# A change to a kernel

A Trainium2 kernel in raw Bass. Each change is traced through the code before it is run; then its result is given, and at the end why.

## The inputs

The reference program's inputs, by name, type and shape:

~~~text
L0_attn_x: float32 [1, 4096, 256]
L0_attn_w_in: float32 [512, 256]
L0_attn_b_in: float32 [512]
L0_attn_A: float32 [256, 64]
L0_attn_Bm: float32 [256, 64]
L0_attn_Cm: float32 [256, 64]
L0_attn_Dv: float32 [256]
L0_attn_w_out: float32 [256, 256]
L0_attn_b_out: float32 [256]
L0_attn_g_norm: float32 [256]
L0_ffn_wg: float32 [256, 8]
L0_ffn_w1: float32 [8, 256, 1024]
L0_ffn_b1: float32 [8, 1024]
L0_ffn_w2: float32 [8, 1024, 256]
L0_ffn_b2: float32 [8, 256]
L1_attn_Wq_down: float32 [256, 1024]
L1_attn_Wk_down: float32 [256, 1024]
L1_attn_Wv_down: float32 [256, 1024]
L1_attn_Wq_up_c: float32 [64, 8]
L1_attn_Wq_up_e: float32 [64, 8]
L1_attn_Wk_up_c: float32 [64, 8]
L1_attn_Wk_up_e: float32 [64, 8]
L1_attn_Wv_up: float32 [64, 16]
L1_attn_Wc: float32 [256, 256]
L1_ffn_input_ids: int32 [2, 128]
L1_ffn_gate_w: float32 [16, 256]
L1_ffn_gate_b: float32 [16]
L1_ffn_w13: float32 [16, 256, 256]
L1_ffn_w2: float32 [16, 256, 128]
L1_ffn_w13_s: float32 [256, 256]
L1_ffn_w2_s: float32 [256, 128]
~~~

## The kernel

This version passes the check below. Parts that the changes do not touch are left out, as marked.

~~~python
from contextlib import ExitStack
import concourse.bass as bass
from concourse import mybir
P = 128
ACT = mybir.ActivationFunctionType
ALU = mybir.AluOpType
AX = mybir.AxisListType
F32 = mybir.dt.float32
BF16 = mybir.dt.bfloat16
U32 = mybir.dt.uint32
F32R = mybir.dt.float32r
T = 4096
D = 256
# ... lines 14 to 17 left out
NT = T // P
NPAIR = TP // P
CH = 512
CHUNKS = 16
# ... lines 22 to 26 left out
JR, RR = 16, 8
X_RUNS = ((0, 8), (8, 16), (16, 24), (24, 32), (32, (WARM + LEN) // BX))
HELD = 32
E_MOE = 8
K_MOE = 2
HID = 1024
CAP = K_MOE * ((T + E_MOE - 1) // E_MOE)
# ... lines 34 to 41 left out
    def __init__(self, sem, base=0):
        self.sem, self.base, self.n = sem, base, 0
# ... lines 44 to 47 left out
def project_in(nc, k, a):
    with ExitStack() as ctx:
        sb, sem = k.sbuf(ctx), k.stage_sem
# ... lines 51 to 61 left out
        const_ready, squares, meansq, root, scaled = (sem(n) for n in (
# ... lines 63 to 71 left out
        ps = k.psum
# ... lines 73 to 109 left out
        def _(pool):
# ... lines 111 to 115 left out
            pool.affine_select(out=k.ident[:, :], in_=k.ident[:, :], compare_op=ALU.not_equal, fill=1.0,
                               base=0, pattern=[[-1, P]], channel_multiplier=1).then_inc(const_ready, 1)
# ... lines 118 to 204 left out
        def _(act):
            act.wait_ge(const_ready, 5)
            for c in range(NC):
# ... lines 208 to 215 left out
                act.activation(rms[:, c % 2, :], ps[:, c, :], ACT.Sqrt, bias=k.eps[:, 0:1], scale=1.0 / D).then_inc(root, 1)
# ... lines 217 to 241 left out
def load_x_rows(sp, k, a, blk):
    for j in range(JR):
        sp.dma_start(k.X[RR * j:RR * j + RR, blk % 2, :, j, :].bitcast(F32),
                     a["x_rows"][blk].rearrange("(m j) (r e) -> j r m e", j=JR, r=RR)[j]).then_inc(k.rows_in[blk % 2], 16)
def scan_chunks(nc, k, a):
# ... lines 247 to 254 left out
    with ExitStack() as ctx:
        sb, sem = k.sbuf(ctx), k.stage_sem
# ... lines 257 to 265 left out
        ps = k.psum
# ... lines 267 to 274 left out
        def _(sp):
            loaded = 0
            for blk in range(2, NBX):
# ... lines 278 to 287 left out
                if blk >= 12 and loaded < NG_LN:
# ... lines 289 to 296 left out
                    sp.dma_start(a["outbox"][loaded * 1024:(loaded + 1) * 1024, :].rearrange("(s p) c -> p s c", p=P),
                                 k.zeros[:, :].unsqueeze(1).to_broadcast([P, 8, D])).then_inc(k.outbox_zeroed, 16)
                    loaded += 1
        @block.tensor
        def _(pe):
            def products(t):
                blk, tl = t // BX, t % BX
                if tl == 0:
                    pe.wait_ge(k.rows_in[blk % 2], 16 * JR * (blk // 2 + 1))
                for g in range(G):
                    if t:
                        pe.wait_ge(h_ready, G * (t - 1) + g + 1)
                    for m in (2 * g, 2 * g + 1):
                        half = (m % 2) * JR * CHUNKS
# ... lines 311 to 332 left out
        def _(pool):
            for t in range(1, STEPS):
                for g, (d0, d1) in enumerate(pool_parts):
                    pool.wait_ge(h_ready, G * (t - 1) + g + 1)
                    pool.tensor_tensor(ha[:, d0:d1, :], state(t - 1, d0, d1),
                                       k.A2[:, d0:d1].unsqueeze(2).to_broadcast([P, d1 - d0, CHUNKS]), ALU.mult).then_inc(pool_ha, 1)
        @block.vector
        def _(dve):
            def decay(t):
                dve.wait_ge(h_ready, G * t)
                dve.tensor_tensor(ha[:, POOL_D:P, :], state(t - 1, POOL_D, P),
                                  ps[:, 0, POOL_D:P].unsqueeze(2).to_broadcast([P, P - POOL_D, CHUNKS]), ALU.mult).then_inc(dve_ha, 1)
            def add(t, g):
# ... lines 346 to 350 left out
                dve.tensor_tensor(u(g), u(g), ha[:, GD * g:GD * (g + 1), :], ALU.add).then_inc(u_ready, 1)
# ... lines 352 to 379 left out
            dve.tensor_tensor(diff.rearrange("p (d c) -> p d c", c=CHUNKS - 1), warm[:, :, 1:], state(STEPS - 1, 0, P)[:, :, 0:CHUNKS - 1],
                              ALU.not_equal).then_inc(compared, 1)
            turn_y(NBY - 1)
            dve.wait_ge(compared, 1)
            dve.tensor_reduce(count[:, :], diff, AX.X, ALU.add).then_inc(counted, 1)
# ... lines 385 to 410 left out
def scan_steps(nc, k, a):
    U = 8
    with ExitStack() as ctx:
        sb, sem = k.sbuf(ctx), k.stage_sem
# ... lines 415 to 424 left out
        def _(dve):
            dve.memset(h[:, (U - 1) % 2, :, :], 0.0).then_inc(zeroed, 1)
            dve.wait_ge(zeroed, 1)
            with dve.Fori(0, TP // U) as i:
                base = i * U
                dve.tensor_copy(xs[:, :, :], k.xpT[:, :, bass.ds(base + WARM, U)]).then_inc(x_slab, 1)
                dve.wait_ge(x_slab, i + 1)
                for t in range(U + 1):
                    if t < U:
                        if t > 0:
                            dve.wait_ge(h_ready, base + t)
                        dve.tensor_tensor(ha[:, t % 2, :, :], h[:, (t - 1) % 2, :, :], k.A[:, :, :], ALU.mult).then_inc(ha_ready, 1)
                        dve.wait_ge(ha_ready, base + t + 1)
# ... lines 438 to 441 left out
                    else:
                        dve.wait_ge(h_ready, base + U)
                    if t > 0:
                        for c in range(DH):
                            last = dve.tensor_tensor_reduce(out=junk[:, :], in0=h[:, (t - 1) % 2, c, :], in1=k.csum[:, c, :],
                                                            scale=1.0, scalar=0.0, op0=ALU.mult, op1=ALU.add,
                                                            accum_out=ys[:, c, t - 1:t])
                            last.then_inc(y_ready, 1)
                            dve.wait_ge(y_ready, (base + t - 1) * DH + c + 1)
# ... lines 451 to 467 left out
class Norm:
# ... lines 469 to 471 left out
    def stats(self, dve, g):
        k = self.k
        added, aggregated, _, _, _ = k.ln_sems
        for n in range(g * LNG, (g + 1) * LNG):
            dve.bn_stats(k.stats[:, n, :], k.stream[:, n, :]).then_inc(added, 1)
# ... lines 477 to 486 left out
    def apply(self, dve, g):
        k = self.k
        _, _, root, inv, normed = k.ln_sems
        dve.wait_ge(root, NT // LNG * self.turn + g + 1)
        dve.reciprocal(k.rstd[:, g * LNG:(g + 1) * LNG], k.rstd[:, g * LNG:(g + 1) * LNG]).then_inc(inv, 1)
        dve.wait_ge(inv, NT // LNG * self.turn + g + 1)
# ... lines 493 to 499 left out
def project_out(nc, k, a, fold):
    norm = Norm(k)
    assert CH == LNG * P
    with ExitStack() as ctx:
        sb, sem = k.sbuf(ctx), k.stage_sem
# ... lines 505 to 512 left out
        ps = k.psum
        block = ctx.enter_context(nc.Block())
        @block.sync
        def _(sp):
# ... lines 517 to 520 left out
            for g in range(NG_LN):
                rows = slice(g * LNG // 2, (g + 1) * LNG // 2)
                norm.wait(sp, g)
                sp.dma_start(a["inbox"][0:T, :].rearrange("(i p j) c -> p i (j c)", p=P, j=2)[:, rows, :],
                             k.stream[:, :, :].rearrange("p (i j) c -> p i (j c)", j=2)[:, rows, :]).then_inc(k.rows_out, 16)
        @block.gpsimd
        def _(pool):
            fold["zeros"](pool)
            pool.iota(counts[:, 0:P], pattern=[[1, P]], base=0, channel_multiplier=0).then_inc(counted, 1)
            pool.iota(counts[:, P:P + 2], pattern=[[1, 2]], base=0, channel_multiplier=2).then_inc(counted, 1)
# ... lines 531 to 534 left out
            for g in range(NG_LN):
                pool.wait_ge(k.x_in[g], 16)
                tiles = k.stream[:, g * LNG:(g + 1) * LNG, :]
                pool.tensor_tensor(tiles, tiles, bo[:, :].unsqueeze(1).to_broadcast([P, LNG, D]), ALU.add).then_inc(biased, 1)
        @block.vector
        def _(dve):
# ... lines 541 to 546 left out
            for i in range(NPAIR):
# ... lines 548 to 551 left out
                dve.tensor_tensor(pair, pair, ps[:, i % 4, 0:D].unsqueeze(1).to_broadcast([P, 2, D]), ALU.add).then_inc(added, 1)
# ... lines 553 to 619 left out
def make_indices(nc, k):
    with ExitStack() as loc:
# ... lines 622 to 625 left out
        def _(pool):
            pool.iota(iota_i[:, :], pattern=[[1, 16]], base=0, channel_multiplier=0).then_inc(made, 1)
            pool.memset(k.before[:, :], 1.0).then_inc(tri, 1)
            pool.wait_ge(tri, 1)
            pool.affine_select(out=k.before[:, :], in_=k.before[:, :], compare_op=ALU.is_ge, fill=0.0,
                               base=-1, pattern=[[1, P]], channel_multiplier=-1).then_inc(tri, 1)
# ... lines 632 to 635 left out
def route_tokens(nc, k, a, fold):
    with ExitStack() as ctx:
        sb, sem = k.sbuf(ctx), k.stage_sem
# ... lines 639 to 642 left out
        mask = sb("route_mask", [P, K_MOE, NT, E_MOE])
# ... lines 644 to 653 left out
        at = sb("route_at", [P, 2, NA], U32)
# ... lines 655 to 663 left out
        ps = k.psum
# ... lines 665 to 686 left out
        def _(act):
# ... lines 688 to 690 left out
            for i in range(4):
# ... lines 692 to 697 left out
                for j in range(2):
                    act.activation(who[:, some, 1, :].rearrange("p (i j) q -> p i j q", j=2)[:, :, j, :],
                                   in_tile[:, some, :].rearrange("p (i j) q -> p i j q", j=2)[:, :, j, :], ACT.Copy,
                                   scale=k.in_pair[:, j:j + 1]).then_inc(low_ready, 1)
            fold["scalar"](act)
        @block.vector
        def _(dve):
# ... lines 705 to 720 left out
            masked = sem("route_masked")
            last.then_inc(masked, 1)
            dve.wait_ge(masked, 1)
# ... lines 724 to 756 left out
            for i in range(4):
                some = slice(i * CHUNK, (i + 1) * CHUNK)
                dve.tensor_tensor(in_tile[:, some, :], k.lane[:, 0:NQ].unsqueeze(1).to_broadcast([P, CHUNK, NQ]),
                                  tile_of[:, some].unsqueeze(2).to_broadcast([P, CHUNK, NQ]), ALU.is_equal).then_inc(tiles_ready, 1)
            for i in range(4):
                some = slice(i * CHUNK, (i + 1) * CHUNK)
                dve.tensor_tensor(in_lane[:, some, :], k.lane[:, :].unsqueeze(1).to_broadcast([P, CHUNK, P]),
                                  lane_of[:, some].unsqueeze(2).to_broadcast([P, CHUNK, P]), ALU.is_equal).then_inc(lanes_ready, 1)
# ... lines 765 to 776 left out
def experts(nc, k, a):
    ST = CAP // P
# ... lines 779 to 783 left out
    with ExitStack() as ctx:
        sb, sem = k.sbuf(ctx), k.stage_sem
# ... lines 786 to 797 left out
        x_in = [sem(f"moe_x_in{g}") for g in range(ST // G)]
# ... lines 799 to 802 left out
        ps = k.psum
# ... lines 804 to 890 left out
        def _(dve):
# ... lines 892 to 902 left out
            def body(e, more):
# ... lines 904 to 912 left out
                for u in range(NY):
                    dve.wait_ge(summed, NY * e + u + 1)
                    dve.tensor_tensor(ye[:, 2 * u:2 * u + 2, :], ps[:, 6 + u % 2, :].rearrange("p (s d) -> p s d", s=2),
                                      b2[:, bass.ds(e, 1), :].to_broadcast([P, 2, D]), ALU.add).then_inc(saved, 1)
# ... lines 917 to 923 left out
        def _(pool):
# ... lines 925 to 938 left out
            for e in range(E_MOE):
# ... lines 940 to 944 left out
                if e >= 1:
                    pool.wait_ge(y_out, 16 * ST * e)
# ... lines 947 to 954 left out
            pool.wait_ge(y_out, 16 * ST * E_MOE)
NH = 16
HD = D // NH
HE = HD // 2
LAT = 64
NCH = T // CH
QT = CH // P
# ... lines 962 to 964 left out
MASKED = -1e30
def fold_weights(k, a, ctx):
    sb, sem = k.sbuf(ctx), k.sem
# ... lines 968 to 975 left out
    def load(sp):
# ... lines 977 to 979 left out
        for g in range(2):
            rows = slice(g * LAT, (g + 1) * LAT)
            for w, (c, e) in enumerate(((a["wq_up_c"], a["wq_up_e"]), (a["wk_up_c"], a["wk_up_e"]))):
                sp.dma_start(up[rows, w, g, 0:HE], c).then_inc(up_in, 16)
                sp.dma_start(up[rows, w, g, HE:HD], e).then_inc(up_in, 16)
# ... lines 985 to 1027 left out
def combine_and_project(nc, k, a):
# ... lines 1029 to 1034 left out
    with ExitStack() as ctx:
        sb, sem = k.sbuf(ctx), k.stage_sem
# ... lines 1037 to 1051 left out
        ps = k.psum
        def columns(part, i):
# ... lines 1054 to 1057 left out
        def bank(m, r, rot=0):
# ... lines 1059 to 1099 left out
        def _(pool):
# ... lines 1101 to 1104 left out
            pool.memset(k.v[:, :, :, HD:HD + 1], 1.0).then_inc(v_ones, 1)
# ... lines 1106 to 1111 left out
        def _(pe):
# ... lines 1113 to 1127 left out
            def plain(m):
# ... lines 1129 to 1132 left out
                project(ps[:, bank(m, PLAIN), :], k.wfold, 0, w, slice(c % XR * CH, (c % XR + 1) * CH)).then_inc(projected[PLAIN], 1)
            def rotated(m):
# ... lines 1135 to 1139 left out
                project(ps[:, bank(m, ROT, 1), :], k.wrot, 0, w, cols).then_inc(projected[ROT], 1)
# ... lines 1141 to 1162 left out
        def _(act):
# ... lines 1164 to 1176 left out
            def v_copy(m):
                act.wait_ge(v_done, m + 1)
                act.activation(k.v[:, 2 * m:2 * m + 2, :, 0:HD], ps[:, 6, :].rearrange("p (n e d) -> p n e d", n=2, d=HD), ACT.Copy).then_inc(v_copied, 1)
# ... lines 1180 to 1200 left out
        def _(dve):
            def add(n, c):
# ... lines 1203 to 1206 left out
                dve.scalar_tensor_tensor(k.stream[:, n, :], got[:, n // 2 % (R // 2), c, n % 2 * D:(n % 2 + 1) * D], k.gate[:, c, n:n + 1], k.stream[:, n, :],
                                         ALU.mult, ALU.add).then_inc(added if c else first, 1)
# ... lines 1209 to 1217 left out
            def rope(m):
# ... lines 1219 to 1224 left out
                dve.tensor_tensor(rest[:, m % 2, :], ps[:, bank(m, ROT), :], cos[:, c % 2, :], ALU.mult).then_inc(t1_ready, 1)
                dve.tensor_tensor(t2[:, m % 2, :], ps[:, bank(m, ROT, 1), :], sin[:, c % 2, :], ALU.mult).then_inc(t2_ready, 1)
                dve.wait_ge(t1_ready, m + 1)
                dve.wait_ge(t2_ready, m + 1)
                dve.tensor_tensor(rest[:, m % 2, :], rest[:, m % 2, :], t2[:, m % 2, :], ALU.add).then_inc(rotated, 1)
            def invert(g):
                _, _, root, inv, _ = k.ln_sems
                tiles = slice(g * LNG, (g + 1) * LNG)
                dve.wait_ge(root, NT // LNG * norm.turn + g + 1)
                dve.reciprocal(k.rstd[:, tiles], k.rstd[:, tiles]).then_inc(inv, 1)
                dve.wait_ge(inv, NT // LNG * norm.turn + g + 1)
# ... lines 1236 to 1253 left out
MIDDLE = ((0, 7), (1, 6), (2, 5), (3, 4))
RISING = ((0, 1), (2, 3), (4, 5), (6, 7))
NPH = NH // 2
NSEG = NPH * len(MIDDLE)
SEGMENTS = RISING + (NPH - 2) * MIDDLE + RISING[::-1]
RING_P = 6
GROUP = 1
WIDE_S = 2
RING_S = 2
S_BANKS = WIDE_S * RING_S
RING_ST = 7 - S_BANKS
SROWS = 3 * HD
MROWS = 2
HALF = CH // 2
def attention_units():
    units = [(n, qc, kt) for n in range(NSEG) for qc in SEGMENTS[n] for kt in range(QT * (qc + 1))]
    rows = [(n, x, i, m) for n in range(NSEG) for x, qc in enumerate(SEGMENTS[n])
            for i in range(QT * qc, QT * qc + QT) for m in range(qc + 1)]
    return units, rows
def heads_of_S(s):
    if WIDE_S == 2:
        return s, (0, 1)
    return s // 2, (s % 2,)
def bank_of_S(s, j):
    return 2 * (s % RING_S) + j if WIDE_S == 2 else s % RING_S
def head_of_T(t):
    return (t % 2) if WIDE_S == 2 else 1 - t % 2
# ... lines 1281 to 1287 stand in the diff
    pe, half, act, dve = 0, [0, 0], 0, 0
    st = av = s = turn = 0
    item, consumed, exped, maxed = 0, {}, {}, {}
    av_end, o_copied, folded, landed = {}, 0, {}, {}
    order_pe, order_dve, order_act = [], [], []
    to_act, to_dve = [], []
    def stream(start, j, columns, diag):
        begin = max(start, half[j])
        half[j] = begin + 30 + 0.42 * columns + (110 if diag else 0)
        return half[j] + LATENCY
    while True:
        while to_act or to_dve:
            queues = [(max(q[0][0], t), name) for q, t, name in ((to_act, act, "act"), (to_dve, dve, "dve")) if q]
            start, name = min(queues)
            if start >= pe:
                break
            ready, kind, x, cost = (to_act if name == "act" else to_dve).pop(0)
            end = start + cost
            if name == "act":
                act = end
# ... lines 1308 to 1314 stand in the diff
                else:
                    o_copied = end
            else:
                dve = end
                order_dve.append((kind, x))
                maxed[x] = end
                r, heads = heads_of_S(x)
                n = rows[r][0]
                if r == last_row[n] and heads[-1] == 1:
                    dve += CLOSE
                    order_dve.append(("MFIN", n))
                    folded[n] = dve
        can = []
        if st < n_t and GROUP * av > st // 2 - RING_P and (item < RING_ST or item - RING_ST in consumed):
            n = units[st // 2][0]
            if n in landed:
                ready = max(landed[n], consumed[item - RING_ST] + SEEN if item >= RING_ST else 0)
                can.append((max(pe, ready), act + sum(w[3] for w in to_act), "ST", st))
        last_exp = 2 * GROUP * (av + 1) - 1
        if last_exp < st and last_exp in exped:
            n, qc, kt = units[GROUP * av]
            if kt or not any(w[1] == "OCOPY" for w in to_act):
                ready = max(exped[last_exp], o_copied if kt == 0 else 0) + SEEN
                can.append((max(pe, ready, max(half)), pe + REACT - 300 * (st // 2 - GROUP * av - 2), "AV", av))
        if s < n_s and (s < RING_S or s - RING_S in maxed) and (st == n_t or rows[heads_of_S(s)[0]][0] <= units[st // 2][0] + 2):
            ready = maxed[s - RING_S] + SEEN if s >= RING_S else 0
            can.append((max(pe, ready), dve + sum(w[3] for w in to_dve), "S", s))
        if turn in folded and (item < RING_ST or (item - RING_ST) in consumed):
            ready = max(folded[turn], consumed[item - RING_ST] if item >= RING_ST else 0) + SEEN
            can.append((max(pe, ready), pe - 2000, "MTURN", turn))
        if not can:
            if not to_act and not to_dve:
                if landed and st < n_t and units[st // 2][0] not in landed:
                    raise ValueError("stuck")
                return order_pe, order_act, order_dve, max(pe, act, dve)
            pe = max(pe, min(max(q[0][0], t) for q, t in ((to_act, act), (to_dve, dve)) if q)) + 1
            continue
        soonest = min(c[0] for c in can)
        pending = [max(q[0][0], t) for q, t in ((to_act, act), (to_dve, dve)) if q]
        if pending and min(pending) < soonest:
            pe = max(pe, min(pending) + 1)
            continue
        start, _, kind, x = min((c for c in can if c[0] <= soonest + SOON), key=lambda c: c[1])
# ... lines 1358 to 1364 stand in the diff
            st += 1
        elif kind == "AV":
            pe = start + 60
            for n, qc, kt in units[GROUP * x:GROUP * (x + 1)]:
                pe += 2 * 0.91 * min(HALF, CH - max(0, kt - QT * qc) * P)
            half[:] = [pe, pe]
            av_end[x] = pe + 100
            av += 1
            if kt == QT * qc + QT - 1:
                to_act.append((pe + 300, "OCOPY", (n, SEGMENTS[n].index(qc)), 350))
        elif kind == "S":
            r, heads = heads_of_S(x)
            n, _, i, m = rows[r]
            columns = min(CH, (i + 1) * P - m * CH)
            for j in heads:
                ready = stream(start, j, columns, m == i // QT)
                start = max(start, half[j] - 240) + 60
            pe = start
            to_dve.append((ready, "MAX", x, (60 + len(heads) * columns) / 0.96))
            s += 1
        else:
            pe = max(start, max(half)) + 120
            half[:] = [pe, pe]
            to_act.append((pe + LATENCY, "MCOPY", (x, item), 250))
            item += 1
            turn += 1
        order_pe.append((kind, x))
def attention(nc, k, a):
    units, rows = attention_units()
    plan_pe, plan_act, plan_dve, _ = attention_plan()
    NU = len(units)
    SCALE = HD ** -0.5
    slots, item = {}, 0
    for kind, x in plan_pe:
        if kind == "ST":
            slots["ST", x] = item
            item += 1
# ... lines 1402 to 1407 stand in the diff
    last_row = {n: r for r, (n, x, i, m) in enumerate(rows)}
    s_before = {n: (last_row[n] + 1) * 2 // WIDE_S for n in range(NSEG)}
    chunk_of = {(n, x): 2 * n + x for n in range(NSEG) for x in range(2)}
    last_group = {(n, SEGMENTS[n].index(qc)): u // GROUP for u, (n, qc, kt) in enumerate(units)}
    with ExitStack() as ctx:
        sb, sem = k.sbuf(ctx), k.stage_sem
        q = sb("q_rows", [P, 2, T], F32R)
        kk = sb("k_rows", [P, 2, T], F32R)
        pt = sb("probs_T", [P, RING_P, 2, CH])
        oacc = sb("o_acc", [P, 3, HALF])
        mx = sb("row_max", [P, 4, 2, 2 * QT, NCH])
        m = sb("max_f", [P, 2, 2, 2 * QT])
        nm = sb("neg_max", [P, 2, P], F32R)
        mT = sb("neg_max_T", [32, 2, P], F32R)
# ... lines 1422 to 1430 stand in the diff
        m_out, m_in = sem("at_m_out"), sem("at_m_in")
        o_out, sums_in, inverted, inv_out, o_in, scaled = (sem("at_" + n) for n in (
            "o_out", "sums_in", "inverted", "inv_out", "o_in", "scaled"))
        qk_in = [sem(f"at_qk_in{b}") for b in range(2)]
        first_in = [sem(f"at_first_in{c}") for c in range(4)]
        ps = k.psum
        block = ctx.enter_context(nc.Block())
        def load_first(eng, dst, w, parts, c):
            cols = slice(2 * CH * c, 2 * CH * (c + 1))
            for j in range(2):
                for r, part in enumerate(parts):
                    at = 64 * j + r * HD
                    eng.dma_start(dst[at:at + HD, 0, cols].bitcast(F32),
                                  a["qk_rows"][w, part, j].rearrange("r x t -> (r x) t")[:, cols]).then_inc(first_in[c], 16)
        @block.sync
        def _(sp):
            def load(p):
                b = p % 2
                if p >= 2:
                    sp.wait_ge(st_done, slots["ST", 2 * first_unit[4 * (p - 1)] - 1] + 1)
                for j in range(2):
                    e = 2 * p + j
                    for dst, w, parts in ((q, 0, (HIGH, LOW, HIGH)), (kk, 1, (HIGH, HIGH, LOW))):
                        for r, part in enumerate(parts):
                            at = 64 * j + r * HD
                            sp.dma_start(dst[at:at + HD, b, :].bitcast(F32),
                                         a["qk_rows"][w, part, e].rearrange("r x t -> (r x) t")).then_inc(qk_in[b], 16)
            def maxima(n):
                p, (qa, qb) = n // 4, SEGMENTS[n]
                sp.wait_ge(taken, slots["MTURN", n] + 1)
                sp.dma_start(a["max_parts"][n % 4, :, :], mT[:, n % 2, :].bitcast(F32)).then_inc(m_out, 16)
                sp.wait_ge(m_out, 16 * (n + 1))
                if n:
                    sp.wait_ge(m_in, 32 * n)
                for j in range(2):
                    at = 64 * j + SROWS
                    sp.dma_start(q[at:at + MROWS, p % 2, :].bitcast(F32).rearrange("r (c t) -> r c t", t=CH)[:, qa:qb + 1:qb - qa, :],
                                 a["max_parts"][n % 4, 16 * j:16 * (j + 1), :].rearrange("(s c t) p -> s c (t p)", s=2, c=2)).then_inc(m_in, 16)
            for c in range(4):
                load_first(sp, q, 0, (HIGH, LOW, HIGH), c)
            for b in range(2):
                for j in range(2):
# ... lines 1473 to 1534 stand in the diff
                n, x, i, mm = rows[r]
                p, b = n // 4, n // 4 % 2
                if s == 0 or rows[heads_of_S(s - 1)[0]][0] != n:
                    if p == 0:
                        pe.wait_ge(first_in[n], 16 * 12)
                    elif n % 4 == 0:
                        pe.wait_ge(qk_in[b], 16 * 12 * ((p + 1) // 2))
                if s >= RING_S:
                    pe.wait_ge(maxed, s - RING_S + 1)
                width = min(CH, (i + 1) * P - mm * CH)
                diag = mm == i // QT
                for j in heads:
                    at = slice(64 * j, 64 * j + SROWS)
# ... lines 1548 to 1557 stand in the diff
                n, qc, kt = units[u]
                b = n // 4 % 2
                at_item = slots["ST", t]
                if t == 0:
                    pe.wait_ge(ones_in, 64)
                if t == 2 * first_unit[n]:
                    pe.wait_ge(m_in, 32 * (n + 1))
                if at_item >= RING_ST:
# ... lines 1566 to 1584 stand in the diff
                    for j in range(2):
                        for half in range(2):
                            lo = max(0, max(0, kt - QT * qc) * P - HALF * half)
                            if lo < HALF:
                                at = 32 * (2 * j + half)
                                last = pe.matmul(ps[at:at + HD + 1, 7, lo:HALF], k.v[:, kt, 2 * (n // 4) + j, :],
                                                 pt[:, u % RING_P, j, HALF * half + lo:HALF * (half + 1)],
                                                 start=(kt == 0), stop=(kt == QT * qc + 1 + 2 * half))
                last.then_inc(av_done, 1)
            def turn(n):
                at_item = slots["MTURN", n]
                pe.wait_ge(m_ready, n + 1)
                if at_item >= RING_ST:
                    pe.wait_ge(taken, at_item + 1 - RING_ST)
                pe.transpose(ps[:, S_BANKS + at_item % RING_ST, 0:P], nm[:, n % 2, :].bitcast(F32), k.ident[:, :]).then_inc(st_done, 1)
# ... lines 1600 to 1609 left out
        def _(act):
            for c in range(4):
                load_first(act, kk, 1, (HIGH, HIGH, LOW), c)
            for kind, x in plan_act:
                if kind == "EXP":
                    t, at_item = x
                    u, j = t // 2, head_of_T(t)
                    n, qc, kt = units[u]
                    o = max(0, kt - QT * qc) * P
                    act.wait_ge(st_done, at_item + 1)
                    if u >= RING_P:
                        act.wait_ge(av_done, (u - RING_P) // GROUP + 1)
                    act.activation(pt[:, u % RING_P, j, o:CH], ps[:, S_BANKS + at_item % RING_ST, o:CH], ACT.Exp, scale=SCALE).then_inc(taken, 1)
                elif kind == "MCOPY":
                    n, at_item = x
                    act.wait_ge(st_done, at_item + 1)
                    if n >= 2:
                        act.wait_ge(m_out, 16 * (n - 1))
                    act.activation(mT[:, n % 2, :], ps[0:32, S_BANKS + at_item % RING_ST, 0:P], ACT.Copy).then_inc(taken, 1)
                else:
                    c = chunk_of[x]
                    act.wait_ge(av_done, last_group[x] + 1)
                    if c >= 3:
                        act.wait_ge(o_out, 16 * (c - 2))
                    act.activation(oacc[:, c % 3, :], ps[:, 7, 0:HALF], ACT.Copy).then_inc(o_copied, 1)
        @block.vector
        def _(dve):
            dve.memset(nm[:, :, :].bitcast(F32), 0.0).then_inc(cleared, 1)
            dve.memset(ps[:, 7, :], 0.0).then_inc(cleared, 1)
            dve.wait_ge(cleared, 2)
            def invert(n):
                dve.wait_ge(sums_in, 16 * (n + 1))
                if n >= 2:
                    dve.wait_ge(inv_out, 16 * (n - 1))
                dve.reciprocal(rcp[:, n % 2, :], sums[:, n % 2, :]).then_inc(inverted, 1)
            def finish(n):
                now = m[:, n % 2, :, :]
                high, low = (nm[:, n % 2, 0:32].rearrange("p (j s x) -> p j s x", j=2, s=2)[:, :, part, :] for part in (HIGH, LOW))
                dve.wait_ge(maxed, s_before[n])
                if n >= 2:
                    dve.wait_ge(taken, slots["MTURN", n - 2] + 1)
                for x, qc in enumerate(SEGMENTS[n]):
                    here = slice(QT * x, QT * (x + 1))
                    dve.tensor_reduce(now[:, :, here], mx[:, n % 4, :, here, 0:qc + 1], AX.X, ALU.max).then_inc(m_step, 1)
                dve.wait_ge(m_step, 3 * n + 2)
                dve.tensor_scalar(high, now, -1.0, None, ALU.mult).then_inc(m_step, 1)
                dve.wait_ge(m_step, 3 * n + 3)
                dve.scalar_tensor_tensor(low, now, -1.0, high.bitcast(F32), ALU.mult, ALU.subtract).then_inc(m_ready, 1)
            for kind, x in plan_dve:
                if kind == "MAX":
                    r, heads = heads_of_S(x)
                    n, c, i, mm = rows[r]
                    width = min(CH, (i + 1) * P - mm * CH)
                    dve.wait_ge(s_done, x + 1)
                    banks = slice(bank_of_S(x, heads[0]), bank_of_S(x, heads[-1]) + 1)
                    dve.tensor_reduce(mx[:, n % 4, heads[0]:heads[-1] + 1, QT * c + i % QT, mm], ps[:, banks, 0:width], AX.X, ALU.max).then_inc(maxed, 1)
                else:
                    finish(x)
                    if x >= 3:
                        invert(x - 3)
            for n in range(NSEG - 3, NSEG):
                invert(n)
def project_attention(nc, k, a, xT):
    norm = Norm(k)
    PAIRS_LN = LNG // 2
    with ExitStack() as ctx:
        sb, sem = k.sbuf(ctx), k.stage_sem
# ... lines 1677 to 1679 left out
        ps = k.psum
# ... lines 1681 to 1724 left out
        def _(dve):
# ... lines 1726 to 1731 left out
            for n in range(NT):
                dve.wait_ge(projected, n + 1)
                dve.tensor_tensor(k.stream[:, n, :], k.stream[:, n, :], ps[:, 4 + n % 4, 0:D], ALU.add).then_inc(added, 1)
# ... lines 1735 to 1745 left out
NE = 16
# ... lines 1747 to 1750 left out
def weigh_experts(nc, k, a, xT):
    with ExitStack() as ctx:
        sb, sem = k.sbuf(ctx), k.stage_sem
# ... lines 1754 to 1764 left out
        mask = sb("mask_b", [P, NT, NE])
        total = sb("total_b", [P, NT])
        loaded, logits, scored, step = (sem("we_" + n) for n in ("loaded", "logits", "scored", "step"))
        ps = k.psum
# ... lines 1769 to 1774 left out
        def _(pe):
# ... lines 1776 to 1784 left out
            for n in range(NT):
                pe.wait_ge(l_copied, n // QT + 1)
# ... lines 1787 to 1824 left out
def swiglu_experts(nc, k, a, xT, out):
# ... lines 1826 to 1828 left out
    with ExitStack() as ctx:
        sb, sem = k.sbuf(ctx), k.stage_sem
# ... lines 1831 to 1839 left out
        ps = k.psum
        block = ctx.enter_context(nc.Block())
        def units(eng, first, step):
# ... lines 1843 to 1854 left out
        def _(sp):
# ... lines 1856 to 1862 left out
            for c in range(NCH):
                norm.wait(sp, c)
                tiles = slice(c * QT // 2, (c + 1) * QT // 2)
                sp.dma_start(out.rearrange("(i p j) c -> p i (j c)", p=P, j=2)[:, tiles, :],
                             k.stream[:, :, :].rearrange("p (i j) c -> p i (j c)", j=2)[:, tiles, :]).then_inc(stored, 16)
# ... lines 1868 to 1974 left out
def build_program(nc, a, out):
    with ExitStack() as ctx:
        k = Parts()
        k.passing = []
        def stage_sem(name):
            k.passing.append(nc.alloc_semaphore(name=name))
            return k.passing[-1]
        k.stage_sem = stage_sem
        k.sem = lambda name: nc.alloc_semaphore(name=name)
        k.sbuf = lambda c: (lambda name, shape, dt=F32: c.enter_context(nc.sbuf_tensor(name, shape, dt)))
        sb = k.sbuf(ctx)
        k.psum = ctx.enter_context(nc.psum_tensor("psum", [P, 8, CH], F32))
        k.stream = sb("stream", [P, NT, D])
# ... lines 1988 to 1994 left out
        k.ln_sems = [k.sem("ln_" + n) for n in ("stats", "aggregated", "root", "inv", "normed")]
# ... lines 1996 to 1999 left out
        k.before = sb("before", [P, P])
# ... lines 2001 to 2011 left out
def build_attention(nc, k, a, out):
    with ExitStack() as ctx:
        sb = k.sbuf(ctx)
        a["qk_rows"] = nc.dram_tensor("qk_rows", [2, 2, NH, 2, HE, T], F32).ap()
        a["max_parts"] = nc.dram_tensor("max_parts", [4, 32, P], F32).ap()
        a["o_raw"] = nc.dram_tensor("o_raw", [NSEG, 2, P, HALF], F32).ap()
        a["o_inv"] = nc.dram_tensor("o_inv", [NSEG, 2 * QT * HALF], F32).ap()
# ... lines 2019 to 2024 left out
        k.attnT = sb("attn_T", [P, DH, T])
# ... lines 2026 to 2032 left out
def build_scan(nc, k, a):
    with ExitStack() as scan:
# ... lines 2035 to 2040 left out
        k.rows_in = [k.stage_sem(f"x_rows_in{i}") for i in range(2)]
# ... lines 2042 to 2089 left out
def rope_tables():
    import numpy as np
    inv = (np.float32(1.0) / np.float32(10000.0) ** (np.arange(0, HE, 2, dtype=np.float32) / np.float32(HE))).astype(np.float32)
# ... lines 2093 to 2109 left out
~~~

## The check

Each version is built for the chip and then run in the instruction-level simulator with its race detector on. The run must end, and the outputs must be finite and agree with the reference within bounds. A version can fail by a data race, a semaphore race, a deadlock, NaN or inf, wrong values, a read of memory that it has not written, or a refusal by the build. The simulator fills memory that was never written with NaN and refuses most reads of bytes that still belong to an earlier tile.

## Change 1, to the kernel above

~~~diff
--- before.py
+++ after.py
@@ -1281,7 +1281,7 @@
 def attention_plan():
     units, rows = attention_units()
     SEEN, SOON = 80, 100
-    LATENCY, LANDED, CLOSE, REACT = 270, 6000, 900, 1000
+    LATENCY, LANDED, CLOSE, REACT, SELECT = 270, 6000, 900, 1000, 700
     last_row = {n: r for r, (n, x, i, m) in enumerate(rows)}
     n_s = len(rows) * 2 // WIDE_S
     n_t = len(units) * 2
@@ -1308,7 +1308,8 @@
                 order_act.append((kind, x))
                 if kind == "EXP":
                     consumed[x[1]] = end
-                    exped[x[0]] = end
+                    n, qc, kt = units[x[0] // 2]
+                    exped[x[0]] = end + (SELECT if kt >= QT * qc else 0)
                 elif kind == "MCOPY":
                     consumed[x[1]] = end
                     landed[x[0]] = end + LANDED
@@ -1358,7 +1359,7 @@
         if kind == "ST":
             n, qc, kt = units[x // 2]
             columns = CH - max(0, kt - QT * qc) * P
-            ready = stream(start, head_of_T(x), columns, kt >= QT * qc)
+            ready = stream(start, head_of_T(x), columns, False)
             pe = max(start, half[head_of_T(x)] - 240) + 60
             to_act.append((ready, "EXP", (x, item), 30 + columns / 0.954))
             item += 1
@@ -1402,6 +1403,8 @@
         elif kind == "MTURN":
             slots["MTURN", x] = item
             item += 1
+    diagonal = [u for u, (n, qc, kt) in enumerate(units) if kt >= QT * qc]
+    last_unit = {n: u for u, (n, qc, kt) in enumerate(units)}
     first_unit = {}
     for u, (n, qc, kt) in enumerate(units):
         first_unit.setdefault(n, u)
@@ -1422,9 +1425,9 @@
         sums = sb("o_sums", [P, 2, 16])
         rcp = sb("o_inverse", [P, 2, 16])
         scale = sb("o_scale", [P, 2, 2, CH])
-        iden = [sb(f"ident_half{h}", [P, P], BF16) for h in range(2)]
-        mask = [sb(f"mask_q_k{h}", [P, P], BF16) for h in range(2)]
-        maskT = [sb(f"mask_k_q{h}", [P, P], BF16) for h in range(2)]
+        iden = sb("ident_b", [P, P], BF16)
+        mask = sb("mask_q_k", [P, P], BF16)
+        masked = sem("at_masked")
         consts, cleared, ones_in = (sem("at_" + n) for n in ("consts", "cleared", "ones_in"))
         s_done, maxed, m_step, m_ready = (sem("at_" + n) for n in ("s_done", "maxed", "m_step", "m_ready"))
         st_done, taken, av_done, o_copied = (sem("at_" + n) for n in ("st_done", "taken", "av_done", "o_copied"))
@@ -1473,62 +1476,82 @@
                     at = 64 * j + SROWS
                     sp.dma_start(kk[at:at + MROWS, b, :].bitcast(F32).rearrange("r (x p) -> r x p", p=P),
                                  k.ones[0:MROWS, :].unsqueeze(1).to_broadcast([MROWS, NT, P])).then_inc(ones_in, 16)
-            for n in range(NSEG):
-                maxima(n)
+            def sums_out(n):
+                for x in range(2):
+                    c = chunk_of[n, x]
+                    sp.wait_ge(o_copied, c + 1)
+                    sp.dma_start(a["o_raw"][n, x], oacc[:, c % 3, :]).then_inc(o_out, 16)
+                    sp.wait_ge(o_out, 16 * (c + 1))
+                if n:
+                    sp.wait_ge(sums_in, 16 * n)
+                if n >= 2:
+                    sp.wait_ge(inverted, n - 1)
+                sp.dma_start(sums[:, n % 2, :],
+                             a["o_raw"][n].rearrange("x (g r) (b c) -> x g r b c", r=32, c=16)[:, :, HD]).then_inc(sums_in, 16)
+            def rows_in(n):
+                p, (qa, qb) = n // 4, SEGMENTS[n]
+                at = 32 * (p % 4)
+                sp.wait_ge(inverted, n + 1)
+                sp.dma_start(a["o_inv"][n].rearrange("(p c) -> p c", p=P), rcp[:, n % 2, :]).then_inc(inv_out, 16)
+                sp.wait_ge(inv_out, 16 * (n + 1))
+                if n:
+                    sp.wait_ge(o_in, 96 * n)
+                if n >= 2:
+                    sp.wait_ge(scaled, n - 1)
+                for j in range(2):
+                    here = slice(at + HD * j, at + HD * (j + 1))
+                    inv = a["o_inv"][n].rearrange("(x g t) -> g x t", x=2, g=2)[j]
+                    sp.dma_start(scale[here, n % 2, :, :], inv.unsqueeze(0).to_broadcast([HD, 2, CH])).then_inc(o_in, 16)
+                    for x, qc in enumerate((qa, qb)):
+                        sp.dma_start(k.attnT[here, p // 4, qc * CH:(qc + 1) * CH].rearrange("d (h c) -> d h c", h=2),
+                                     a["o_raw"][n, x].rearrange("(j h r) c -> j r h c", j=2, h=2)[j, 0:HD]).then_inc(o_in, 16)
+            for n in range(NSEG + 2):
+                if n >= 2:
+                    sums_out(n - 2)
+                if n < NSEG:
+                    maxima(n)
+                if n >= 4:
+                    rows_in(n - 4)
                 if n == 1:
                     load(1)
                 if n % 4 == 0 and 1 < n // 4 + 1 < NPH and n:
                     load(n // 4 + 1)
+            rows_in(NSEG - 2)
+            rows_in(NSEG - 1)
         @block.gpsimd
         def _(pool):
-            for h in range(2):
-                for t in (iden[h], mask[h], maskT[h]):
-                    pool.memset(t[:, :], 0.0).then_inc(consts, 1)
-            pool.wait_ge(consts, 6)
-            for h in range(2):
-                for half in range(2):
-                    rows_ = slice(64 * half, 64 * half + 64)
-                    pool.affine_select(out=iden[h][rows_, :], in_=iden[h][rows_, :], compare_op=ALU.not_equal, fill=1.0,
-                                       base=64 * h, pattern=[[-1, P]], channel_multiplier=1).then_inc(consts, 1)
-                    pool.affine_select(out=mask[h][rows_, :], in_=mask[h][rows_, :], compare_op=ALU.is_ge, fill=MASKED,
-                                       base=64 * h, pattern=[[-1, P]], channel_multiplier=1).then_inc(consts, 1)
-                    pool.affine_select(out=maskT[h][rows_, :], in_=maskT[h][rows_, :], compare_op=ALU.is_ge, fill=MASKED,
-                                       base=-64 * h, pattern=[[1, P]], channel_multiplier=-1).then_inc(consts, 1)
+            for t in (iden, mask):
+                pool.memset(t[:, :], 0.0).then_inc(consts, 1)
+            pool.wait_ge(consts, 2)
+            pool.affine_select(out=iden[:, :], in_=iden[:, :], compare_op=ALU.not_equal, fill=1.0,
+                               base=0, pattern=[[-1, P]], channel_multiplier=1).then_inc(consts, 1)
+            pool.affine_select(out=mask[:, :], in_=mask[:, :], compare_op=ALU.is_ge, fill=MASKED,
+                               base=0, pattern=[[-1, P]], channel_multiplier=1).then_inc(consts, 1)
+            pool.wait_ge(consts, 4)
             def normalize(n):
                 p, (qa, qb) = n // 4, SEGMENTS[n]
                 at = 32 * (p % 4)
-                pool.wait_ge(inverted, n + 1)
-                pool.dma_start(a["o_inv"][n].rearrange("(p c) -> p c", p=P), rcp[:, n % 2, :]).then_inc(inv_out, 16)
-                pool.wait_ge(inv_out, 16 * (n + 1))
-                if n >= 2:
-                    pool.wait_ge(scaled, n - 1)
-                for j in range(2):
-                    here = slice(at + HD * j, at + HD * (j + 1))
-                    inv = a["o_inv"][n].rearrange("(x g t) -> g x t", x=2, g=2)[j]
-                    pool.dma_start(scale[here, n % 2, :, :], inv.unsqueeze(0).to_broadcast([HD, 2, CH])).then_inc(o_in, 16)
-                    for x, qc in enumerate((qa, qb)):
-                        pool.dma_start(k.attnT[here, p // 4, qc * CH:(qc + 1) * CH].rearrange("d (h c) -> d h c", h=2),
-                                       a["o_raw"][n, x].rearrange("(j h r) c -> j r h c", j=2, h=2)[j, 0:HD]).then_inc(o_in, 16)
                 pool.wait_ge(o_in, 96 * (n + 1))
                 out = k.attnT[at:at + 32, p // 4, :].rearrange("d (c t) -> d c t", t=CH)[:, qa:qb + 1:qb - qa, :]
                 pool.tensor_tensor(out, out, scale[at:at + 32, n % 2, :, :], ALU.mult).then_inc(scaled, 1)
-            for n in range(NSEG):
-                for x in range(2):
-                    c = chunk_of[n, x]
-                    pool.wait_ge(o_copied, c + 1)
-                    pool.dma_start(a["o_raw"][n, x], oacc[:, c % 3, :]).then_inc(o_out, 16)
-                    pool.wait_ge(o_out, 16 * (c + 1))
-                if n >= 2:
-                    pool.wait_ge(inverted, n - 1)
-                pool.dma_start(sums[:, n % 2, :],
-                               a["o_raw"][n].rearrange("x (g r) (b c) -> x g r b c", r=32, c=16)[:, :, HD]).then_inc(sums_in, 16)
-                if n >= 2:
-                    normalize(n - 2)
-            normalize(NSEG - 2)
-            normalize(NSEG - 1)
+            for c, u in enumerate(diagonal):
+                n, qc, kt = units[u]
+                o = (kt - QT * qc) * P
+                if c:
+                    pool.wait_ge(masked, c)
+                pool.wait_ge(taken, slots["ST", 2 * u + 1] + 1)
+                corner = pt[:, u % RING_P, :, o:o + P]
+                pool.affine_select(out=corner, in_=corner, compare_op=ALU.is_ge, fill=0.0, base=0,
+                                   pattern=[[0, 2], [1, P]], channel_multiplier=-1).then_inc(masked, 1)
+                if u == last_unit[n] and n >= 4:
+                    pool.wait_ge(masked, c + 1)
+                    normalize(n - 4)
+                    pool.wait_ge(scaled, n - 3)
+            for n in range(NSEG - 4, NSEG):
+                normalize(n)
         @block.tensor
         def _(pe):
-            pe.wait_ge(consts, 18)
+            pe.wait_ge(consts, 4)
             pe.wait_ge(cleared, 2)
             def scores(s):
                 r, heads = heads_of_S(s)
@@ -1548,10 +1571,8 @@
                     last = pe.matmul(ps[:, bank_of_S(s, j), 0:width], q[at, b, i * P:(i + 1) * P], kk[at, b, mm * CH:mm * CH + width],
                                      start=True, stop=not diag)
                 if diag:
-                    for h in range(2):
-                        for j in heads:
-                            at = slice(64 * j, 64 * j + 64)
-                            last = pe.matmul(ps[:, bank_of_S(s, j), width - P:width], iden[h][at, :], mask[h][at, :], start=False, stop=(h == 1))
+                    for j in heads:
+                        last = pe.matmul(ps[:, bank_of_S(s, j), width - P:width], iden[:, :], mask[:, :], start=False, stop=True)
                 last.then_inc(s_done, 1)
             def scores_T(t):
                 u, j = t // 2, head_of_T(t)
@@ -1566,19 +1587,15 @@
                     pe.wait_ge(taken, at_item + 1 - RING_ST)
                 bank = S_BANKS + at_item % RING_ST
                 o = max(0, kt - QT * qc) * P
-                diag = kt >= QT * qc
                 at = slice(64 * j, 64 * j + SROWS + MROWS)
-                last = pe.matmul(ps[:, bank, o:CH], kk[at, b, kt * P:(kt + 1) * P],
-                                 q[at, b, qc * CH + o:(qc + 1) * CH], start=True, stop=not diag)
-                if diag:
-                    at = slice(64 * j, 64 * j + 64)
-                    for h in range(2):
-                        last = pe.matmul(ps[:, bank, o:o + P], iden[h][at, :], maskT[h][at, :], start=False, stop=(h == 1))
-                last.then_inc(st_done, 1)
+                pe.matmul(ps[:, bank, o:CH], kk[at, b, kt * P:(kt + 1) * P],
+                          q[at, b, qc * CH + o:(qc + 1) * CH], start=True, stop=True).then_inc(st_done, 1)
             def values(g):
                 pe.wait_ge(taken, slots["ST", 2 * GROUP * (g + 1) - 1] + 1)
                 for u in range(GROUP * g, GROUP * (g + 1)):
                     n, qc, kt = units[u]
+                    if kt >= QT * qc:
+                        pe.wait_ge(masked, diagonal.index(u) + 1)
                     c = chunk_of[n, SEGMENTS[n].index(qc)]
                     if kt == 0 and c:
                         pe.wait_ge(o_copied, c)
~~~

### Trace

1. Inventory in diff order.
   - `attention_plan`: adds SELECT = 700, raises `exped` for diagonal units, and drops the diagonal cost of ST.
   - `attention`: adds `diagonal` and `last_unit`.
   - Constants: six BF16 tiles become `iden` and `mask`. Semaphore `masked` is new.
   - Sync: gains `sums_out` (o_raw, oacc, sums) and `rows_in` (rcp, o_inv, scale, attnT), spread over 34 trips.
   - GpSimd: builds two constants, runs `affine_select` on `pt` corners, and calls `normalize(n - 4)`.
   - Tensor: waits `consts` 4, uses one K=128 mask matmul per head in S and none in ST, and makes `values` wait on `masked`.

2. Plan. `n, qc, kt = units[x[0] // 2]` rebinds names that every later use assigns again before reading. A larger `exped` only raises `ready` in the AV candidate, so it changes order and adds no gate. ST numbering still follows PE order. `to_act` is a FIFO filled in that order, so `taken` on the strict-FIFO ScalarE counts items by their slot number.

3. Constants. Two memsets bring `consts` to 2, GpSimd waits for 2, two selects bring it to 4, and PE waits for 4. Each select touches its own tile after its memset. `mask` keeps 0 where p - col >= 0 and otherwise -1e30; p is the query and col the key, so the S mask is causal. `iden.T @ mask` over 128 rows equals the old sum of two 64-row halves. Space shrinks by four tiles of 256 bytes per partition.

4. Does the 128-row matmul clash with the 48-row S matmul in the same bank? S for head 1 reads partitions 64..111 and writes `bank_of_S(s, 1)`; the mask matmul reads partitions 0..127 and adds to that bank. The Trainium skill's PSUM page names a collision between different row tiles of one tiling mode. Here the second matmul takes the whole array, including the row groups of the first, so it is no separate row tile beside it. The TensorE page says matmuls start and complete in program order. The two heads use banks 2(s%2) and 2(s%2)+1, so their open groups do not clear each other's bits. The accumulate follows `start=True` on a superset of its columns. The skill does not describe a change of tile size within one bank, so some doubt remains.

5. ST without a mask. One matmul with `start=True, stop=True` writes o:CH, and EXP reads exactly o:CH. Future keys now give exp(0.25*(score - max)) instead of 0. Can that reach inf? It takes a difference above about 350; for normalized projections that is unlikely. The S path still computes the max over causal keys only.

6. The select. `corner = pt[:, u % 6, :, o:o + P]` has shape [128, 2, 128], F32 in SBUF, legal memory for GpSimd. The value is 0*j + q - p, kept where q >= p. `pt` holds keys on partitions and queries on columns, so this is the transpose of `mask`. For qc=0, kt=0: o=0 and columns 0..127. For kt=3: o=384, columns 384..511. Columns below o are skipped by `values` through `lo`: for kt=3, half 0 gives lo=384, not below HALF, and half 1 gives lo=128.

7. Ordering on `pt`. The select waits `taken >= slots["ST", 2u+1] + 1`, which covers both heads. `values` waits `masked >= diagonal.index(u) + 1`. GpSimd visits `diagonal` in unit order and waits `masked, c` first, so the count is exact: first unit 1, fourth unit 4, last 256 (32 segments, two chunks, four tiles). Reuse of slot u%6 waits `av_done`, raised after the matmul that waited on `masked`. That closes both read-after-write and write-after-read.

8. Semaphores on sync. Within `sums_out`, each o_out increment is waited in full before the next: n=0 gives 16, 32. `sums_in` waits 16n before the next issue. `rows_in` issues 2*(1+2) = 6 DMAs, 96 per n, and waits `o_in, 96 * n` before more. `inv_out` is waited at 16(n+1). Thus no partial counts of two groups mix. The move to an HWDGE queue involves F32 to F32 only, with no cast or accumulate.

9. Buffers. oacc slot c%3: OCOPY waits 16(c-2), meaning chunk c-3 has landed. sums slot: `inverted, n - 1` means invert(n-2) has read it. rcp slot: invert waits `inv_out, 16 * (n - 1)`. scale slot: `scaled, n - 1` means normalize(n-2) finished. o_raw is read only after o_out was waited; o_inv only after inv_out.

10. Can sync now close a cycle? Trip n is sums_out(n-2), maxima(n), rows_in(n-4).
   - ST of segment n needs maxima(n), which needs MTURN n and, behind sums_out(n-2) on the sync queue, the AV of segment n-2. Every segment has at least 12 units and ST leads AV by at most 6, so segment n-2 has closed.
   - OCOPY (n,1) needs chunk (n-1,0), stored on trip n+1 after maxima(n), rows_in(n-4) and any load. load(n//4+1) waits for ST before segment n, already past.
   - rows_in(n-4) needs invert(n-4), placed after finish(n-1), and normalize(n-6), placed at the last unit of segment n-2. Both precede it.
   - normalize(n-4) at the end of segment n needs rows_in(n-4), trip n. Already reachable.

11. DVE side. After finish(n), invert(n-3) waits sums_in from trip n-1 and `inv_out` for n-5, also trip n-1 and therefore after maxima(n-1). Could PE's MTURN n-1 sit behind an S that needs DVE past finish(n)? Such an S belongs to segment n+1, and the plan admits it only when ST stands in segment n-1, which needs `n in landed`, hence MTURN n-1 earlier. The chain is acyclic.

12. Tail. Trip 32: sums_out(30), rows_in(28) with scaled >= 27, from segment 30's last unit. Trip 33: sums_out(31) waits inverted 30, that is invert(29), which needs inv_out for 27 from trip 31; then rows_in(29) waits scaled 28, normalize(27) at segment 31's end. rows_in(30) waits normalize(28), rows_in(31) waits normalize(29). GpSimd runs normalize(28..31), each waiting 96(n+1). Inverts 30 and 31 need inv_out for 28 and 29. All counts are reached.

13. GpSimd neighbours. The skill warns that consecutive Pool instructions are no barrier across cores. Each select waits for its predecessor, `masked, c + 1` precedes normalize, and `scaled, n - 3` follows it. The final four normalizes touch distinct column chunks. `last_unit` is always kt = QT*qc+3, hence diagonal, so normalize 0..27 all run.

14. Weighing. No fault was followed to a failure. The riskiest new access is the in-place select on `pt` between EXP and AV, closed by `pe.wait_ge(masked, diagonal.index(u) + 1)`. Residual doubt lies in the full-row mask matmul beside 64-row S matmuls and in the zero-step select pattern. The forecast is a pass.

Verdict before the run: it passes the check (chance of passing: 80 in 100).

### Result

The version passed the check.

## Why change 1 passed

A near version failed with a semaphore race:

~~~text
SemaphoreRace: DVE (I-35513) waits for semaphore $159 at_sums_in >= 16, which can be met by SP (I-12483) (incremented it to 16) and also by SP (I-12496) (incremented it to 32): on hardware the wait may pass after either.
~~~

From that version to this one (the hunks that bear on the fault; 9 others are left out):

~~~diff
--- before.py
+++ after.py
@@ -1483,4 +1483,6 @@
                     sp.dma_start(a["o_raw"][n, x], oacc[:, c % 3, :]).then_inc(o_out, 16)
                     sp.wait_ge(o_out, 16 * (c + 1))
+                if n:
+                    sp.wait_ge(sums_in, 16 * n)
                 if n >= 2:
                     sp.wait_ge(inverted, n - 1)
@@ -1493,4 +1495,6 @@
                 sp.dma_start(a["o_inv"][n].rearrange("(p c) -> p c", p=P), rcp[:, n % 2, :]).then_inc(inv_out, 16)
                 sp.wait_ge(inv_out, 16 * (n + 1))
+                if n:
+                    sp.wait_ge(o_in, 96 * n)
                 if n >= 2:
                     sp.wait_ge(scaled, n - 1)
~~~

The easiest break is the handover of `sums_in` on the sync queue. In `sums_out`, `inverted, n - 1` proves only that the reciprocal of segment n-2 is done, and for n = 1 that wait is absent. So at n = 1 nothing else printed makes SP see the previous segment's `sums_in` increment before it issues the next sums DMA.

The added `sp.wait_ge(sums_in, 16 * n)` does that. At n = 1 the value must be 16 before the second sums DMA starts, so DVE's `sums_in, 16 * (n + 1)` can be met by one DMA only. The near version lacks this line, and its message names the pair: the DVE wait `at_sums_in >= 16` could be met by the increment to 16 or the one to 32. The message gives the checker's rule. The DMA page supports it for the chip: two DMAs in flight on one semaphore can fill each other's count.

The twin line `sp.wait_ge(o_in, 96 * n)` separates the six-DMA groups; `scaled, n - 1` proves only group n-2. Its absence was not run alone.

The old GpSimd code issued sums without such a wait and passed. A later increment is also safe when it is ordered after the wait that did not count it; whether the old waits and plan order gave that is not traced here.

The trace in hindsight. The forecast was right. Step 8 decided it: "`sums_in` waits 16n before the next issue", and `o_in` is waited at 96n.

Step 11 is false in "which needs `n in landed`, hence MTURN n-1 earlier". That test guards dispatch of an ST; an S is admitted on `units[st // 2][0] + 2`, a position that does not require MTURN n-1. The run shows no deadlock under the actual plan, but the step did not prove it.

Step 14 says "64-row S matmuls"; `SROWS` is 3 * 16 = 48, as step 4 had it. It also ranked the `pt` select riskiest, while the near run broke at `sums_in`.

The result settles, for the checker only, the full-row mask matmul and the zero-step select pattern.

To carry over. When DMAs that share a counting semaphore move to another queue, check that each new group is ordered after the full previous count, for instance by the issuer's wait for it, or after the consumer's wait. A buffer-reuse wait that trails by two groups does not give that.
